# A change to a kernel

A Trainium2 kernel in Tile. Each change is traced through the code before it is run; then its result is given, and at the end why.

## The kernel

This version passes the check below. Parts that the changes do not touch are left out, as marked.

~~~python
from contextlib import ExitStack
import concourse.bass as bass
import concourse.tile as tile
from concourse import mybir
from concourse.masks import make_identity
from concourse._compat import with_exitstack
F32 = mybir.dt.float32
BF16 = mybir.dt.bfloat16
I32 = mybir.dt.int32
I16 = mybir.dt.int16
AF = mybir.ActivationFunctionType
ALU = mybir.AluOpType
AX = mybir.AxisListType
PSUM = bass.MemoryType.PSUM
DRAM = bass.MemoryType.DRAM
P = 128
C = 256
H = W = 32
N = H * W
HALF = N // 2
NT = N // P
EPS = 1e-5
NH, KD, HD = 16, 16, 64
DH, HID = NH * HD, 1024
PW = W + 1
PF = 1152
NCH = PF // P
TR = PW * PW
CORNERS = [(0, 0), (0, 1), (1, 0), (1, 1)]
CB = 64
K2 = 9
G3, GC = 4, 32
GK = G3 * K2
# ... lines 34 to 37 left out
QP = N // 4
# ... lines 39 to 44 left out
COL, NCOL = {}, 0
for _name, _n in _COLS:
    COL[_name] = NCOL
    NCOL += _n
BN_L1A, BN_L1B, BN_L1C, BN_L3A, BN_L3B = 0, 1, 2, 4, 5
def interior(flat, rows=H, row0=0):
    o = (row0 + 1) * PW
    return flat[:, o : o + rows * PW].rearrange("c (r w) -> c r w", w=PW)[:, :, 1 : W + 1]
def tap(flat, t, rows, row0):
    o = (row0 + t // 3) * PW + t % 3
    return flat[:, o : o + rows * PW].rearrange("c (r w) -> c r w", w=PW)[:, :, 0:W]
def window(flat, sx, sy, rows=H, row0=0):
    o = (row0 + sy) * VW + sx
    return flat[:, o : o + rows * VW].rearrange("c (r w) -> c r w", w=VW)[:, :, 0:W]
def pixels(ap):
    return ap.rearrange("c (r w) -> c r w", w=W)
@with_exitstack
def conv_seq_kernel(ctx: ExitStack, tc: tile.TileContext, d: dict, out: bass.AP):
    nc = tc.nc
    x_in = d["x"]
    B = x_in.shape[0]
    const = ctx.enter_context(tc.tile_pool(name="const", bufs=1))
    dram = ctx.enter_context(tc.tile_pool(name="dram", bufs=1, space=DRAM))
    x = const.tile([P, 2, B, N], F32, name="x")
    for b in range(B):
        nc.sync.dma_start(x[:, :, b, :], x_in[b].rearrange("(t p) h w -> p t (h w)", p=P))
    ident = const.tile([P, P], F32, name="ident")
    make_identity(nc, ident)
    eps = const.tile([P, 1], F32, name="eps")
    nc.vector.memset(eps, EPS)
    vec = const.tile([P, NCOL], F32, name="vec")
    nc.scalar.dma_start(vec, d["vec"])
    def col(name, i=0, n=1, p=P):
        o = COL[name] + i
        return vec[:p, o : o + n]
    bn_s = const.tile([P, 7], F32, name="bn_s")
    bn_t = const.tile([P, 7], F32, name="bn_t")
    nc.scalar.activation(bn_s, col("bn_v", 0, 7), AF.Sqrt, bias=eps)
    nc.vector.reciprocal(bn_s, bn_s)
    nc.vector.tensor_mul(bn_s, bn_s, col("bn_g", 0, 7))
    nc.vector.tensor_mul(bn_t, bn_s, col("bn_m", 0, 7))
    nc.vector.tensor_sub(bn_t, col("bn_b", 0, 7), bn_t)
    shift_dcn = const.tile([P, 1], F32, name="shift_dcn")
    nc.vector.tensor_mul(shift_dcn, bn_s[:, BN_L1B : BN_L1B + 1], col("dcn_b"))
    nc.vector.tensor_add(shift_dcn, shift_dcn, bn_t[:, BN_L1B : BN_L1B + 1])
    shift_out = const.tile([P, 2], F32, name="shift_out")
    nc.vector.tensor_mul(shift_out, bn_s[:, BN_L3B : BN_L3B + 2], col("b_out", 0, 2))
    nc.vector.tensor_add(shift_out, shift_out, bn_t[:, BN_L3B : BN_L3B + 2])
    stats = const.tile([P, 3, 2, B * 2, 6], F32, name="stats")
    mv = const.tile([P, 3, 2, 2], F32, name="mv")
    def batch_norm(i, gamma, beta, pre=None):
        for t in range(2):
            nc.vector.bn_aggr(mv[:, i, t, :], stats[:, i, t, :, :].rearrange("p n s -> p (n s)"))
        mean, var = mv[:, i, :, 0], mv[:, i, :, 1]
        s = const.tile([P, 2], F32, name=f"norm_s{i}")
        t_ = const.tile([P, 2], F32, name=f"norm_t{i}")
        if pre is not None:
            nc.vector.tensor_mul(var, var, pre)
            nc.vector.tensor_mul(var, var, pre)
            nc.vector.tensor_mul(mean, mean, pre)
        nc.scalar.activation(s, var, AF.Sqrt, bias=eps)
        nc.vector.reciprocal(s, s)
        nc.vector.tensor_mul(s, s, gamma)
        nc.vector.tensor_mul(t_, mean, s)
        nc.vector.tensor_sub(t_, beta, t_)
# ... lines 110 to 115 stand in the diff
        wk = w.tile([P, 2, 256], F32, name="wk")
        for dst, name in ((wq, "wqT"), (wk, "wkT")):
# ... lines 118 to 124 stand in the diff
        bv = w.tile([P, 8], F32, name="bv")
        nc.scalar.dma_start(bv, d["bv"].rearrange("(t p) -> p t", p=P))
        bq4 = w.tile([P, 2], F32, name="bq4")
        bk = w.tile([P, 2], F32, name="bk")
        for dst, name in ((bq4, "bq"), (bk, "bk")):
            for c in range(4):
                src = d["vec"][:, COL[name] + c : COL[name] + c + 1].rearrange("(n r) o -> n r o", r=32)
                for j in range(4):
                    r0 = (c % 2) * 64 + j * KD
                    nc.scalar.dma_start(dst[r0 : r0 + KD, c // 2 : c // 2 + 1], src[j, 0:KD, :])
        nc.vector.tensor_scalar_mul(bq4, bq4, 4.0)
        row16 = w.tile([P, 1], F32, name="row16")
        nc.vector.tensor_add(row16, ident[:, 16:17], ident[:, 48:49])
        nc.vector.tensor_add(row16, row16, ident[:, 80:81])
        nc.vector.tensor_add(row16, row16, ident[:, 112:113])
        qs = [w.tile([P, N], F32, name=f"q{i}") for i in range(2)]
        ks = [w.tile([P, N], F32, name=f"k{i}") for i in range(2)]
        for i in range(2):
            nc.gpsimd.memset(qs[i], 0.0)
            nc.vector.tensor_copy(ks[i], row16.to_broadcast([P, N]))
        ones = w.tile([P, HD], F32, name="ones_a")
        nc.vector.memset(ones, 1.0)
        yp = s0.enter_context(tc.tile_pool(name="a_y", bufs=1))
        qp = s0.enter_context(tc.tile_pool(name="a_q", bufs=1))
        vp = s0.enter_context(tc.tile_pool(name="a_v", bufs=2))
        op = s0.enter_context(tc.tile_pool(name="a_o", bufs=4))
        ep = s0.enter_context(tc.tile_pool(name="a_e", bufs=6))
        ap = s0.enter_context(tc.tile_pool(name="a_t", bufs=4))
        sp = s0.enter_context(tc.tile_pool(name="a_s", bufs=2))
        ps_s = s0.enter_context(tc.tile_pool(name="ps_s", bufs=3, space=PSUM))
        ps_p = s0.enter_context(tc.tile_pool(name="ps_p", bufs=3, space=PSUM))
        ps_v = s0.enter_context(tc.tile_pool(name="ps_v", bufs=2, space=PSUM))
        for b in range(B):
# ... lines 158 to 160 left out
        s1, t1 = batch_norm(0, col("g1", 0, 2), col("b1", 0, 2))
        def bank():
            return ps_p.tile([P, 512], F32, name="pb")
        bpv = w.tile([P, 2], F32, name="bpv")
        for t in range(2):
            ps = bank()
            for i in range(8):
                nc.tensor.matmul(ps[:, 0:1], wp[:, i, t * P : (t + 1) * P], bv[:, i : i + 1], start=i == 0, stop=i == 7)
            nc.vector.tensor_add(bpv[:, t : t + 1], ps[:, 0:1], col("bp", t))
        ys, qus, vss, outs = {}, {}, {}, {}
        def normed(b, t):
            if t == 0:
                ys[b] = yp.tile([P, 2, N], F32, name="y")
            nc.vector.tensor_scalar(ys[b][:, t, :], x[:, t, b, :], s1[:, t : t + 1], t1[:, t : t + 1], ALU.mult, ALU.add)
        def project_qk(b, g2, i):
            if i == 0:
                qus[b, g2] = [qp.tile([P, N], F32, name=n) for n in ("qu", "ku")]
            which, h = ((0, 0), (1, 0), (1, 1), (0, 1))[i]
            wt, scale, bias = ((wq, 4.0, bq4), (wk, 1.0, bk))[which]
            cols = slice(h * HALF, (h + 1) * HALF)
            ps = bank()
            for t in range(2):
                nc.tensor.matmul(ps, wt[:, t, g2 * P : (g2 + 1) * P], ys[b][:, t, cols], start=t == 0, stop=t == 1)
            nc.scalar.activation(qus[b, g2][which][:, cols], ps, AF.Identity, bias=bias[:, g2 : g2 + 1], scale=scale)
        def spread(b, g):
            for u, dst in zip(qus[b, g // 2], (qs[g % 2], ks[g % 2])):
                for j in range(4):
                    r0 = (g % 2) * 64 + j * KD
                    nc.sync.dma_start(dst[32 * j : 32 * j + KD, :], u[r0 : r0 + KD, :])
        def project_v(b, g, i):
            if i == 0:
                vss[b, g] = vp.tile([P, NT, 256], F32, name="v")
            ps = bank()
            for mt in (2 * i, 2 * i + 1):
                for t in range(2):
                    nc.tensor.matmul(
                        ps[:, (mt % 2) * 256 : (mt % 2 + 1) * 256], ys[b][:, t, mt * P : (mt + 1) * P],
                        wv[:, t, g * 256 : (g + 1) * 256], start=t == 0, stop=t == 1,
                    )
            nc.scalar.copy(vss[b, g][:, 2 * i : 2 * i + 2, :], ps.rearrange("p (m c) -> p m c", c=256))
        maxima = {}
        def score_max(m, j, s):
            b, g, h = m
            q, k = qs[g % 2], ks[g % 2]
            if m not in maxima:
                maxima[m] = sp.tile([P, 4, 4, 2], F32, name="pm")
            qt, kh = s // 2, s % 2
            ps = bank()
            r = slice(32 * j, 32 * j + KD)
# ... lines 210 to 212 left out
        def enter_max(m):
            b, g, h = m
            nm = sp.tile([P, 32], F32, name="nm")
            nc.vector.memset(nm[:, 16:32], 0.0)
            nc.vector.tensor_reduce(
                nm[:, 0:16].rearrange("p (j q) -> p j q", q=4), maxima.pop(m).rearrange("p q j k -> p j q k"), AX.X, ALU.max, negate=True
            )
            line = sp.tile([32, P], F32, name="line")
# ... lines 221 to 225 left out
        es = {}
        def exps(m, kt, j):
            b, g, h = m
            q, k = qs[g % 2], ks[g % 2]
            if j % 2 == 0:
                es[m, kt, j // 2] = ep.tile([P, 2, HALF], F32, name="e")
            ps = ps_s.tile([P, HALF], F32, name="sc")
            r = slice(32 * j, 32 * j + 32)
            nc.tensor.matmul(ps, k[r, kt * P : (kt + 1) * P], q[r, h * HALF : (h + 1) * HALF], start=True, stop=True)
            nc.scalar.activation(es[m, kt, j // 2][:, j % 2, :], ps, AF.Exp)
        avs, sums = {}, {}
        def attend(m, kt, pair):
            b, g, h = m
            if kt == 0:
                avs[m, pair] = ps_v.tile([P, HALF], F32, name="av")
            av, e = avs[m, pair], es[m, kt, pair]
            for i in range(2):
                j = 2 * pair + i
                nc.tensor.matmul(
# ... lines 245 to 255 stand in the diff
                nc.scalar.copy(outs[b, g, pair][:, h * HALF : (h + 1) * HALF], avs.pop((m, pair)))
        rows = {}
        def total(m, pair):
            ps = bank()
            for i in range(2):
# ... lines 261 to 266 stand in the diff
        def scale(m, pair):
            b, g, h = m
            o = outs[b, g, pair][:, h * HALF : (h + 1) * HALF]
            nc.gpsimd.tensor_mul(o, rows.pop((m, pair)), o)
        def add_projected(b, g, t, h):
            ps = bank()
            for i in range(2):
# ... lines 274 to 278 left out
            if g == 0:
                nc.vector.scalar_tensor_tensor(xs, ps, bpv[:, t : t + 1], xs, ALU.add, ALU.add)
# ... lines 281 to 284 left out
        groups = [(b, g) for b in range(B) for g in range(4)]
        blocks = [(b, g, h) for b, g in groups for h in range(2)]
        nblk = len(blocks)
# ... lines 288 to 290 left out
        def plan(step, half, f, *args):
            work.setdefault((step, half), []).append(lambda: f(*args))
        for n, m in enumerate(blocks):
            b, g, h = m
            t0 = n * NT
            i = groups.index((b, g)) + 1
            nxt = groups[i] if i < len(groups) else None
            if nxt and h == 0:
                if nxt[1] % 2 == 0:
                    for i in range(4):
                        plan(t0 + i // 2, i % 2, project_qk, nxt[0], nxt[1] // 2, i)
                plan(t0 + (2 if nxt[1] % 2 == 0 else 0), 0, spread, *nxt)
# ... lines 303 to 319 stand in the diff
            for pair in range(2):
                for e in range(2):
                    if 0 <= t + 1 < steps:
                        exps(blocks[ne[0]], ne[1], 2 * pair + e)
                    if nm[0] < nblk:
                        score_max(blocks[nm[0]], 2 * (1 - pair) + e, nm[1])
                if 0 <= t < steps:
                    attend(blocks[t // NT], t % NT, pair)
                for f in work.pop((t, pair), ()):
                    f()
        with tc.manual_schedule(engines={mybir.EngineType.PE, mybir.EngineType.Activation, mybir.EngineType.DVE, mybir.EngineType.Pool}):
            for t in range(2):
                normed(0, t)
            for i in range(4):
                project_qk(0, 0, i)
            spread(0, 0)
            for i in range(4):
                project_v(0, 0, i)
            for t in range(-AHEAD, steps + 2 * NT):
                step(t)
            assert not work
    acc_d = dram.tile([B, P, 2, N], I16, name="acc_d")
# ... lines 342 to 371 stand in the diff
        ws = w.tile([P, 2, 9, C], BF16, name="ws")
        xbs = [w.tile([P, 2, PF], BF16, name=f"xb{i}") for i in range(2)]
# ... lines 374 to 402 stand in the diff
            nc.scalar.activation(ws[:, t], wf, AF.Sign)
            nc.scalar.activation(wf, wf, AF.Abs)
            size = w.tile([P, C], F32, name=f"size{t}")
            nc.vector.tensor_reduce(size, wf.rearrange("p k o -> p o k"), AX.X, ALU.add)
            return size
        def scale_signs(sizes):
            ps = bank()
            for o in range(2):
                for t in range(2):
                    nc.tensor.matmul(ps[:, o : o + 1], sizes[t][:, o * P : (o + 1) * P], ones, start=t == 0, stop=t == 1)
            nc.vector.tensor_scalar_mul(scaling, ps[:, 0:2], 1.0 / (9 * C))
        hids = {}
# ... lines 415 to 423 stand in the diff
            ps = po.tile([P, HALF], F32, name="po")
            for ht in range(8):
                nc.tensor.matmul(ps, w2[:, ht, t * P : (t + 1) * P], hids[b, h, ht], start=ht == 0, stop=ht == 7)
            xs = x[:, t, b, h * HALF : (h + 1) * HALF]
            nc.vector.scalar_tensor_tensor(xs, ps, col("bb2", t), xs, ALU.add, ALU.add)
        def corners(pool, wpool, pos, mask, npts, order):
            shape = [P, NT, npts, 2]
            nc.vector.tensor_scalar(pos, pos, -1.0, float(H), ALU.max, ALU.min)
            near = pool.tile(shape, I32, name="near")
            nc.vector.tensor_copy(near, pos)
# ... lines 434 to 436 left out
            nc.vector.tensor_tensor(over, low, pos, ALU.is_gt)
            nc.vector.tensor_sub(low, low, over)
            nc.vector.tensor_scalar_min(low, low, float(H - 1))
            hi = over
            nc.vector.tensor_sub(hi, pos, low)
            lo = pos
            nc.vector.tensor_scalar(lo, hi, -1.0, 1.0, ALU.mult, ALU.add)
            iy, ix = order
            cell = pool.tile([P, NT, npts], F32, name="cell")
            nc.vector.scalar_tensor_tensor(cell, low[:, :, :, iy], float(PW), low[:, :, :, ix], ALU.mult, ALU.add)
            wts = wpool.tile([P, NT, npts, 4], F32, name="wts")
            wm = pool.tile([P, NT, npts], F32, name="wm")
            for dy, wy in ((0, lo), (1, hi)):
                nc.vector.tensor_mul(wm, wy[:, :, :, iy], mask)
# ... lines 451 to 453 left out
        def write_table(dst, v, shift):
            nc.sync.dma_start(dst[0 : P - shift], v[shift:P, 0, :])
            body = dst[P - shift : (NCH - 1) * P - shift]
            nc.sync.dma_start(body.rearrange("(t p) c -> p t c", p=P), v[:, 1 : NCH - 1, :])
            tail = (NCH - 1) * P - shift
            nc.sync.dma_start(dst[tail:TR], v[0 : TR - tail, NCH - 1, :])
        tables, offs, wtss, idxs, gs, sts, xcs = {}, {}, {}, {}, {}, {}, {}
        def reduced(b):
            ps = bank()
# ... lines 463 to 505 stand in the diff
        def gather(b, t):
            g = gp.tile([P, K2, 4 * CB], F32, name="g")
            for k in range(K2):
                nc.gpsimd.indirect_dma_start(
                    out=g[:, k, :], out_offset=None, in_=tables[b],
                    in_offset=bass.IndirectOffsetOnAxis(ap=idxs[b][:, t, k : k + 1], axis=0),
# ... lines 512 to 550 stand in the diff
            h2 = h2s[b]
            pss = [bank() for _ in range(2)]
            for h in range(2):
                r = slice(h * CB, (h + 1) * CB)
                nc.tensor.matmul(pss[h], c3[r, t * P : (t + 1) * P], h2[r, :], start=True, stop=True)
            i = BN_L1C + t
            for h in range(2):
                xs = x[:, t, b, h * HALF : (h + 1) * HALF]
                nc.vector.scalar_tensor_tensor(xs, pss[h], bn_s[:, i : i + 1], xs, ALU.mult, ALU.add)
            xs = x[:, t, b, :]
            nc.scalar.activation(xs, xs, AF.Relu, bias=bn_t[:, i : i + 1])
        def sign(b):
# ... lines 563 to 569 stand in the diff
                    nc.tensor.matmul(
                        ps, ws[:, t, k, o * P : (o + 1) * P], tap(xbs[b % 2][:, t, :], k, H // 2, h * H // 2),
                        start=n == 0, stop=n == 17,
# ... lines 573 to 611 stand in the diff
    with ExitStack() as s3_:
        w = s3_.enter_context(tc.tile_pool(name="d_w", bufs=1))
        wc = w.tile([P, 2, 9, P], F32, name="wc")
        nc.sync.dma_start(wc, d["l3_wcv1"].rearrange("(t p) k o -> p t k o", p=P))
        winp = w.tile([P, P], F32, name="winp")
        nc.sync.dma_start(winp, d["l3_winp"])
        wout = w.tile([P, C], F32, name="wout")
        nc.sync.dma_start(wout, d["l3_wout"])
        binp = w.tile([P, 1], F32, name="binp")
        nc.sync.dma_start(binp, d["l3_binp"].unsqueeze(1))
# ... lines 622 to 627 left out
        for src, dst in ((wom0, wom), (bom0, bom)):
            for i in range(2):
                nc.vector.tensor_copy(
                    dst[:, i * GK : (i + 1) * GK].rearrange("p (k g) -> p g k", g=G3),
                    src[:, i : 2 * GK : 2].rearrange("p (g k) -> p g k", k=K2),
                )
            nc.vector.tensor_copy(
                dst[:, 2 * GK :].rearrange("p (k g) -> p g k", g=G3), src[:, 2 * GK :].rearrange("p (g k) -> p g k", k=K2),
            )
        center = w.tile([P, P], F32, name="center")
        nc.vector.tensor_scalar_add(center, ident, -1.0 / P)
# ... lines 639 to 643 left out
        nc.vector.tensor_copy(identb, ident)
        xpad = w.tile([P, 2, PF], F32, name="xpad")
        nc.gpsimd.memset(xpad, 0.0)
        h3s = [w.tile([P, PF], F32, name=f"h3_{i}") for i in range(2)]
# ... lines 648 to 650 left out
        largest = w.tile([P, B], F32, name="largest")
        sb = s3_.enter_context(tc.tile_pool(name="d_sb", bufs=2))
        one = s3_.enter_context(tc.tile_pool(name="d_one", bufs=1))
        gp = s3_.enter_context(tc.tile_pool(name="d_g", bufs=4))
        pp = s3_.enter_context(tc.tile_pool(name="d_ps", bufs=2, space=PSUM))
        pw = s3_.enter_context(tc.tile_pool(name="d_pw", bufs=2, space=PSUM))
        pa = s3_.enter_context(tc.tile_pool(name="d_pa", bufs=1, space=PSUM))
        def bank3():
            return pp.tile([P, 512], F32, name="ps")
        group = w.tile([P, G3], F32, name="group")
        nc.vector.tensor_reduce(group, ident.rearrange("p (g c) -> p g c", c=GC), AX.X, ALU.add)
        sel = w.tile([SR, SB, P], BF16, name="sel")
        for s in range(SB):
            spread = sb.tile([P, SB, 3, G3], F32, name="spread")
            nc.vector.memset(spread, 0.0)
            nc.vector.tensor_copy(spread[:, s], group.unsqueeze(1).to_broadcast([P, 3, G3]))
            ps = bank3()
            nc.tensor.transpose(ps[:SR, :P], spread.rearrange("p s q g -> p (s q g)"), ident)
            nc.vector.tensor_copy(sel[:, s, :], ps[:SR, :P])
        def front(b):
            ac = sb.tile([P, 2, N], I16, name="ac")
            nc.sync.dma_start(ac, acc_d[b])
            for t in range(2):
                xs = x[:, t, b, :]
                nc.vector.scalar_tensor_tensor(xs, ac[:, t, :], s3[:, t : t + 1], xs, ALU.mult, ALU.add)
                nc.vector.tensor_scalar_add(xs, xs, t3[:, t : t + 1])
                nc.scalar.copy(interior(xpad[:, t, :]), pixels(xs))
            h3, v3 = h3s[b % 2], v3s[b % 2]
            for h in range(2):
                ps = bank3()
                n = 0
                for t in range(2):
                    for k in range(9):
                        nc.tensor.matmul(
                            ps, wc[:, t, k, :], tap(xpad[:, t, :], k, H // 2, h * H // 2), start=n == 0, stop=n == 17,
                        )
                        n += 1
                nc.scalar.activation(
                    interior(h3, H // 2, h * H // 2), pixels(ps), AF.Silu,
                    bias=bn_t[:, BN_L3A : BN_L3A + 1], scale=bn_s[:, BN_L3A : BN_L3A + 1],
                )
            for h in range(2):
# ... lines 693 to 704 stand in the diff
                ps = bank3()
                nc.tensor.matmul(ps, center, dw[:, cols], start=True, stop=True)
                nc.scalar.copy(ce[:, cols], ps)
                nc.scalar.activation(sq[:, cols], ps, AF.Square)
            ps = bank3()
            for j in range(4):
                nc.tensor.matmul(ps[32 * j : 32 * j + 32, :QP], mean_w, sq[:, j * QP : (j + 1) * QP], start=True, stop=True)
            rs = one.tile([P, QP], F32, name="rs")
            nc.scalar.activation(rs, ps[:, :QP], AF.Sqrt, bias=eps)
            nc.vector.reciprocal(rs, rs)
            for j in range(4):
                ps = bank3()
                nc.tensor.matmul(ps[:, :QP], ones3[32 * j : 32 * j + 1, :], rs[32 * j : 32 * j + 1, :], start=True, stop=True)
                cols = slice(j * QP, (j + 1) * QP)
                nc.vector.tensor_mul(ce[:, cols], ps[:, :QP], ce[:, cols])
            ge = dw
            nc.scalar.activation(ge, ce, AF.Gelu, bias=col("ln_b"), scale=col("ln_g"))
            om = one.tile([P, NT, 3 * GK], F32, name="om")
            for h in range(2):
# ... lines 724 to 728 left out
                nc.vector.tensor_add(
                    om[:, 4 * h : 4 * h + 4, :], ps[:, :432].rearrange("p (t o) -> p t o", o=108),
                    bom.unsqueeze(1).to_broadcast([P, 4, 108]),
                )
            off = om[:, :, : 2 * GK]
            hat = one.tile([P, 3, NT, 2 * GK], F32, name="hat")
            nc.scalar.activation(hat[:, 0], off, AF.Relu, scale=-1.0)
            nc.scalar.activation(hat[:, 2], off, AF.Relu)
            nc.scalar.activation(hat[:, 1], off, AF.Abs)
            nc.vector.tensor_reduce(largest[:, b : b + 1], hat[:, 1].rearrange("p t o -> p (t o)"), AX.X, ALU.max)
            nc.vector.tensor_scalar(hat[:, 1], hat[:, 1], -1.0, 1.0, ALU.mult, ALU.add)
            mt = om[:, :, 2 * GK :].rearrange("p t (k g) -> p t k g", g=G3)
            top = one.tile([P, NT, G3], F32, name="top")
            mask = one.tile([P, NT, GK], F32, name="mask")
            mk = mask.rearrange("p t (k g) -> p t k g", g=G3)
            tb = top.unsqueeze(2).to_broadcast([P, NT, K2, G3])
            nc.vector.tensor_reduce(top, mt.rearrange("p t k g -> p t g k"), AX.X, ALU.max)
            nc.vector.tensor_sub(mk, mt, tb)
            nc.scalar.activation(mask, mask, AF.Exp)
            nc.vector.tensor_reduce(top, mk.rearrange("p t k g -> p t g k"), AX.X, ALU.add)
            nc.vector.reciprocal(top, top)
            nc.vector.tensor_mul(mk, mk, tb)
            ws = one.tile([P, NT, 5, 5 * G3], F32, name="ws")
            nc.vector.memset(ws, 0.0)
            mx = one.tile([P, 3, NT, GK], F32, name="mx")
            nc.vector.tensor_mul(mx, hat[:, :, :, :GK], mask.unsqueeze(1).to_broadcast([P, 3, NT, GK]))
            for i in range(3):
                pt = one.tile([P, 3, NT, GK], F32, name="pt", bufs=2)
                nc.vector.tensor_mul(pt, hat[:, :, :, GK:], mx[:, i].unsqueeze(1).to_broadcast([P, 3, NT, GK]))
# ... lines 758 to 760 left out
            parts = one.tile([P, NT, 25, 3, G3], BF16, name="parts")
# ... lines 762 to 770 left out
                ps = pp.tile([P, N], BF16, name="ps")
# ... lines 772 to 775 left out
        def back(b, v3, wT):
            acc = pa.tile([P, N], F32, name="acc")
            part = sb.tile([P, N], F32, name="part")
            on_pe = [s for s in range(25) if s % 5 in (1, 3)]
            on_pool = [s for s in range(25) if s not in on_pe]
            held = None
            for s in range(25):
                i, r = divmod(s, SB)
                k = SR if i < 2 else 300 - 2 * SR
                ps = pw.tile([P, N], F32, name="pw")
                for h in range(2):
                    cols = slice(h * HALF, (h + 1) * HALF)
# ... lines 788 to 790 left out
                if s in on_pe:
                    for h in range(2):
                        cols = slice(h * HALF, (h + 1) * HALF)
                        nc.tensor.matmul(acc[:, cols], ident, pr[:, cols], start=s == on_pe[0], stop=s == on_pe[-1])
                elif s == on_pool[0]:
                    held = pr
# ... lines 797 to 801 left out
            for h in range(2):
                cols = slice(h * HALF, (h + 1) * HALF)
# ... lines 804 to 812 left out
        for b in range(B):
            nxt = front(b + 1) if b + 1 < B else None
# ... lines 815 to 818 left out
        ps = bank3()
# ... lines 820 to 825 left out
    with tc.If(nc.values_load(flag[0:1, 0:1]) > 0):
        with ExitStack() as s3_:
# ... lines 828 to 842 left out
            grid = w.tile([P, NT, GK, 2], F32, name="grid3")
# ... lines 844 to 853 left out
            sb = s3_.enter_context(tc.tile_pool(name="d_sb", bufs=2))
            one = s3_.enter_context(tc.tile_pool(name="d_one", bufs=1))
# ... lines 856 to 858 left out
                return pp.tile([P, 512], F32, name="ps")
            def l3_front(b):
# ... lines 861 to 863 left out
                for h in range(2):
# ... lines 865 to 872 left out
                    nc.scalar.activation(
                        interior(h3, H // 2, h * H // 2), pixels(ps), AF.Silu,
                        bias=bn_t[:, BN_L3A : BN_L3A + 1], scale=bn_s[:, BN_L3A : BN_L3A + 1],
                    )
                v = sb.tile([P, NCH, P], F32, name="v3")
                for c0 in range(0, NCH, 4):
                    c1_ = min(c0 + 4, NCH)
                    ps = bank3()
                    for ch in range(c0, c1_):
                        dst = ps[:, (ch - c0) * P : (ch - c0 + 1) * P]
# ... lines 883 to 885 left out
                table = dram.tile([G3 * TR, 4 * GC], F32, name=f"table3_{b}")
# ... lines 887 to 889 left out
                dw = one.tile([P, N], F32, name="dw")
# ... lines 891 to 895 left out
                for h in range(2):
                    cols = slice(h * HALF, (h + 1) * HALF)
# ... lines 898 to 919 left out
                mask = one.tile([P, NT, GK], F32, name="mask")
# ... lines 921 to 933 left out
                pos = one.tile([P, NT, GK, 2], F32, name="pos")
# ... lines 935 to 939 left out
            def l3_back(b, table, idx, wts):
                for h in range(2):
                    psT = bank3()
                    for tt in range(4):
                        t = 4 * h + tt
                        o = sb.tile([P, G3, GC], F32, name="o")
                        for g in range(G3):
# ... lines 947 to 952 left out
                            gv = gt.rearrange("p k (q c) -> p (k q) c", c=GC)
                            wt = wts[:, t, g * K2 : (g + 1) * K2, :].rearrange("p k q -> p (k q)")
# ... lines 955 to 974 left out
def _layout(inputs):
# ... lines 976 to 986 left out
    def cols(a, n):
# ... lines 988 to 1040 left out
~~~

## The check

Each version is built for the chip and then run in the instruction-level simulator with its race detector on. The run must end, and the outputs must be finite and agree with the reference within bounds. A version can fail by a data race, a semaphore race, a deadlock, NaN or inf, wrong values, a read of memory that it has not written, or a refusal by the build. The simulator fills memory that was never written with NaN and refuses most reads of bytes that still belong to an earlier tile. Tile gives a tile its slot at its first write; tiles of one tag take their slots in the order in which the code first writes them, while other ready work may be reordered; a deadlock over slots is found when the kernel is built.

## Change 1, to the kernel above

~~~diff
--- before.py
+++ after.py
@@ -110,6 +110,7 @@
         if pre is not None:
             nc.vector.tensor_mul(s, s, pre)
         return s, t_
+    wide = const.tile([P, 2, HID], F32, name="wide")
     with ExitStack() as s0:
         w = s0.enter_context(tc.tile_pool(name="a_w", bufs=1))
         wq = w.tile([P, 2, 256], F32, name="wq")
@@ -118,7 +119,7 @@
             src = d[name].rearrange("(t p) (n r) -> p t n r", p=P, r=32)
             for t in range(2):
                 nc.sync.dma_start(dst[:, t, :].rearrange("p (n r) -> p n r", r=KD), src[:, t, :, 0:KD])
-        wv = w.tile([P, 2, DH], F32, name="wv")
+        wv = wide
         nc.sync.dma_start(wv, d["wvT"].rearrange("(t p) o -> p t o", p=P))
         wp = w.tile([P, 8, C], F32, name="wp")
         nc.sync.dma_start(wp, d["wpT"].rearrange("(t p) o -> p t o", p=P))
@@ -245,11 +246,12 @@
                     av[i * HD : (i + 1) * HD, :], vss[b, g][:, kt, j * HD : (j + 1) * HD], e[:, i, :],
                     start=kt == 0, stop=kt == NT - 1,
                 )
+            eng = nc.vector if m == blocks[-1] and pair else nc.gpsimd
             if kt == 1:
                 sums[m, pair] = ap.tile([P, 2, HALF], F32, name="esum")
-                nc.gpsimd.tensor_add(sums[m, pair], es.pop((m, 0, pair)), es.pop((m, 1, pair)))
+                eng.tensor_add(sums[m, pair], es.pop((m, 0, pair)), es.pop((m, 1, pair)))
             elif kt > 1:
-                nc.gpsimd.tensor_add(sums[m, pair], sums[m, pair], es.pop((m, kt, pair)))
+                eng.tensor_add(sums[m, pair], sums[m, pair], es.pop((m, kt, pair)))
             if kt == NT - 1:
                 if h == 0:
                     outs[b, g, pair] = op.tile([P, N], F32, name="o")
@@ -261,6 +263,14 @@
                 nc.tensor.matmul(ps[i * HD : (i + 1) * HD, :], ones, sums[m, pair][:, i, :], start=True, stop=True)
             rows[m, pair] = sp.tile([P, HALF], F32, name="r")
             nc.scalar.copy(rows[m, pair], ps)
+        def total_at_once(m, pair):
+            ps = bank()
+            for i in range(2):
+                nc.tensor.matmul(ps[i * HD : (i + 1) * HD, :], ones, sums[m, pair][:, i, :], start=True, stop=True)
+            rows[m, pair] = sp.tile([P, HALF], F32, name="r")
+            for i in range(4):
+                cols = slice(i * P, (i + 1) * P)
+                nc.vector.reciprocal(rows[m, pair][:, cols], ps[:, cols])
         def invert(m, pair, i):
             r = rows[m, pair][:, i * P : (i + 1) * P]
             nc.vector.reciprocal(r, r)
@@ -303,17 +313,24 @@
             if nxt:
                 for i in range(2):
                     plan(t0 + 4 + i, 0, project_v, *nxt, 2 * h + i)
+                if h == 1 and nxt == groups[-1]:
+                    plan(t0 + 6, 0, nc.sync.dma_start, wide, d["w1T"].rearrange("(t p) o -> p t o", p=P))
                 if h == 1 and nxt[1] == 3 and nxt[0] + 1 < B:
                     for t in range(2):
                         plan(t0 + 6 + t, 0, normed, nxt[0] + 1, t)
             t1_ = t0 + NT
             for pair in range(2):
-                plan(t1_ + 2 + pair, 0, total, m, pair)
-                for i in range(4):
-                    plan(t1_ + 3 + pair + i // 2, i % 2, invert, m, pair, i)
+                if m == blocks[-1]:
+                    plan(t1_, 0, total_at_once, m, pair)
+                else:
+                    plan(t1_ + 2 + pair, 0, total, m, pair)
+                    for i in range(4):
+                        plan(t1_ + 3 + pair + i // 2, i % 2, invert, m, pair, i)
                 plan(t1_ + 5 + pair, 0, scale, m, pair)
             for t in range(2):
                 plan(t1_ + (7, 10)[t], 1, add_projected, b, g, t, h)
+            if m == blocks[-1]:
+                plan(t1_ + 1, 0, nc.scalar.activation, w.tile([P, 1], F32, name="root"), eps, AF.Sqrt)
             plan(t1_ - AHEAD, 0, enter_max, m)
         def step(t):
             ne, nm = divmod(t + 1, NT), divmod(t + AHEAD, NT)
@@ -342,30 +359,34 @@
     scaling = const.tile([P, 2], F32, name="scaling")
     with ExitStack() as s1_:
         w = s1_.enter_context(tc.tile_pool(name="b_w", bufs=1))
-        w1 = w.tile([P, 2, HID], F32, name="w1")
-        nc.sync.dma_start(w1, d["w1T"].rearrange("(t p) o -> p t o", p=P))
+        w1 = wide
         w2 = w.tile([P, 8, C], F32, name="w2")
         nc.sync.dma_start(w2, d["w2T"].rearrange("(t p) o -> p t o", p=P))
         c1 = w.tile([P, 2, CB], F32, name="c1")
         nc.sync.dma_start(c1, d["l1_w1T"].rearrange("(t p) o -> p t o", p=P))
-        woff = w.tile([CB, 9, 32], F32, name="woff")
+        woff = w.tile([P, 6, 32], F32, name="woff")
         nc.gpsimd.memset(woff, 0.0)
-        nc.sync.dma_start(woff[:, :, 0:27], d["l1_woff"])
-        boff = w.tile([CB, 1], F32, name="boff")
+        for ky in range(3):
+            for h in range(2):
+                nc.sync.dma_start(woff[h * CB : (h + 1) * CB, ky, 0:27], d["l1_woff"][:, 3 * ky + h, :])
+        nc.sync.dma_start(woff[0:CB, 3:6, 0:27], d["l1_woff"][:, 2:9:3, :])
+        boff = w.tile([P, 1], F32, name="boff")
         nc.gpsimd.memset(boff, 0.0)
+        for i in range(4):
+            nc.sync.dma_start(boff[32 * i : 32 * i + 27, :], d["vec"][0:27, COL["boff"] : COL["boff"] + 1])
         c3 = w.tile([P, C], F32, name="c3")
         twice = w.tile([P, 4], F32, name="twice")
         for h in range(2):
             nc.sync.dma_start(c3[h * CB : (h + 1) * CB, :], d["l1_w3T"])
-            nc.sync.dma_start(boff[32 * h : 32 * h + 27, :], d["vec"][0:27, COL["boff"] : COL["boff"] + 1])
             for i, (src, j) in enumerate(((bn_s, BN_L1A), (bn_t, BN_L1A), (bn_s, BN_L1B), (shift_dcn, 0))):
                 nc.scalar.copy(twice[h * CB : (h + 1) * CB, i : i + 1], src[:CB, j : j + 1])
         wd = w.tile([P, 5, CB], F32, name="wd")
         nc.sync.dma_start(wd[:, 0:4, :], d["l1_w2"][0:512].rearrange("(t p) o -> p t o", p=P))
-        nc.sync.dma_start(wd[0:CB, 4, :], d["l1_w2"][512:576])
+        for h in range(2):
+            nc.sync.dma_start(wd[h * CB : (h + 1) * CB, 4, :], d["l1_w2"][512:576])
         grid = w.tile([P, NT, K2, 2], F32, name="grid1")
         nc.sync.dma_start(grid, d["grid1"])
-        h1 = w.tile([CB, PF], F32, name="h1")
+        h1 = w.tile([P, PF], F32, name="h1")
         nc.gpsimd.memset(h1, 0.0)
         ones = w.tile([P, 1], F32, name="ones")
         nc.vector.memset(ones, 1.0)
@@ -374,29 +395,23 @@
         for t in xbs:
             nc.gpsimd.memset(t, 0.0)
         sb = s1_.enter_context(tc.tile_pool(name="b_sb", bufs=2))
-        hp = s1_.enter_context(tc.tile_pool(name="b_h", bufs=12))
+        hp = s1_.enter_context(tc.tile_pool(name="b_h", bufs=10))
         one = s1_.enter_context(tc.tile_pool(name="b_one", bufs=1))
         gp = s1_.enter_context(tc.tile_pool(name="b_g", bufs=3))
         pm = s1_.enter_context(tc.tile_pool(name="b_pm", bufs=2, space=PSUM))
         po = s1_.enter_context(tc.tile_pool(name="b_po", bufs=1, space=PSUM))
         pl = s1_.enter_context(tc.tile_pool(name="b_pl", bufs=3, space=PSUM))
-        px = s1_.enter_context(tc.tile_pool(name="b_px", bufs=1, space=PSUM))
+        pw = s1_.enter_context(tc.tile_pool(name="b_pw", bufs=1, space=PSUM))
         pc = s1_.enter_context(tc.tile_pool(name="b_pc", bufs=1, space=PSUM))
         def bank():
             return pl.tile([P, 512], F32, name="pl")
-        def fold_norm():
-            s2, t2 = batch_norm(1, col("g2", 0, 2), col("b2", 0, 2))
-            ps = bank()
-            for ht in range(8):
-                for t in range(2):
-                    nc.tensor.matmul(
-                        ps[:, ht : ht + 1], w1[:, t, ht * P : (ht + 1) * P], t2[:, t : t + 1], start=t == 0, stop=t == 1,
-                    )
-            bb1 = w.tile([P, 8], F32, name="bb1")
-            nc.vector.tensor_add(bb1, ps[:, 0:8], col("bb1", 0, 8))
-            for t in range(2):
-                nc.vector.tensor_scalar_mul(w1[:, t, :], w1[:, t, :], s2[:, t : t + 1])
-            return bb1
+        near_p = pw.tile([P, 512], F32, name="near_p")
+        ys = {}
+        def normed(b, h):
+            ys[b, h] = sb.tile([P, 2, HALF], F32, name="y")
+            cols = slice(h * HALF, (h + 1) * HALF)
+            for t in range(2):
+                nc.vector.tensor_scalar(ys[b, h][:, t, :], x[:, t, b, cols], s2[:, t : t + 1], t2[:, t : t + 1], ALU.mult, ALU.add)
         def signs(t):
             wf = gp.tile([P, 9, C], F32, name="g")
             nc.sync.dma_start(wf, d["l2_w"][t * P : (t + 1) * P])
@@ -415,9 +430,9 @@
         def hidden(b, h, ht):
             ps = pm.tile([P, HALF], F32, name="pm")
             for t in range(2):
-                nc.tensor.matmul(ps, w1[:, t, ht * P : (ht + 1) * P], x[:, t, b, h * HALF : (h + 1) * HALF], start=t == 0, stop=t == 1)
+                nc.tensor.matmul(ps, w1[:, t, ht * P : (ht + 1) * P], ys[b, h][:, t, :], start=t == 0, stop=t == 1)
             hh = hp.tile([P, HALF], F32, name="hid")
-            nc.scalar.activation(hh, ps, AF.Relu, bias=bb1[:, ht : ht + 1])
+            nc.scalar.activation(hh, ps, AF.Relu, bias=col("bb1", ht))
             nc.vector.tensor_scalar_min(hh, hh, 6.0)
             hids[b, h, ht] = hh
         def mlp_out(b, h, t):
@@ -463,43 +478,45 @@
             for t in range(2):
                 for h in range(2):
                     nc.tensor.matmul(ps[h * CB : (h + 1) * CB, :], c1[:, t, :], x[:, t, b, h * HALF : (h + 1) * HALF], start=t == 0, stop=t == 1)
-            for h in range(2):
-                r = slice(h * CB, (h + 1) * CB)
-                nc.scalar.activation(
-                    interior(h1, H // 2, h * H // 2), pixels(ps[r, :]), AF.Relu, bias=twice[r, 1:2], scale=twice[r, 0:1],
-                )
+            for s in range(2):
+                for h in range(2):
+                    r = slice(h * CB, (h + 1) * CB)
+                    o = (h * H // 2 + 1) * PW - s
+                    dst = h1[s * CB : (s + 1) * CB, o : o + H // 2 * PW].rearrange("c (r w) -> c r w", w=PW)[:, :, 1 : W + 1]
+                    nc.scalar.activation(dst, pixels(ps[r, :]), AF.Relu, bias=twice[r, 1:2], scale=twice[r, 0:1])
         def table(b):
             v = one.tile([P, NCH, CB], F32, name="v1")
             for c0, c1_ in ((0, 8), (8, NCH)):
                 ps = bank()
                 for ch in range(c0, c1_):
-                    nc.tensor.transpose(ps[:, (ch - c0) * CB : (ch - c0 + 1) * CB], h1[:, ch * P : (ch + 1) * P], ident[:CB, :CB])
+                    nc.tensor.transpose(ps[:, (ch - c0) * CB : (ch - c0 + 1) * CB], h1[:CB, ch * P : (ch + 1) * P], ident[:CB, :CB])
                 nc.scalar.copy(v[:, c0:c1_, :].rearrange("p a c -> p (a c)"), ps[:, : (c1_ - c0) * CB])
             tables[b] = dram.tile([TR, 4 * CB], F32, name=f"table1_{b}")
             for i, (dy, dx) in enumerate(CORNERS):
                 write_table(tables[b][:, i * CB : (i + 1) * CB], v, dy * PW + dx)
         def offsets(b):
-            offc = one.tile([CB, HALF], F32, name="offc")
-            ps = bank()
-            for k in range(9):
-                for h in range(2):
+            offc = one.tile([P, QP], F32, name="offc")
+            ps = bank()
+            for i in range(6):
+                r = P if i < 3 else CB
+                for q in range(4):
                     nc.tensor.matmul(
-                        ps[32 * h : 32 * h + 32, :], woff[:, k, :], tap(h1, k, H // 2, h * H // 2), start=k == 0, stop=k == 8,
+                        ps[32 * q : 32 * q + 32, :QP], woff[:r, i, :], tap(h1[:r, :], 3 * (i % 3) + (0 if i < 3 else 2), H // 4, q * H // 4),
+                        start=i == 0, stop=i == 5,
                     )
-            nc.scalar.activation(offc, ps[:CB, :], AF.Identity, bias=boff)
+            nc.scalar.activation(offc, ps[:, :QP], AF.Identity, bias=boff)
             offs[b] = offc
         def places(b):
             offc = offs.pop(b)
             ps = bank()
-            for t in range(4):
-                nc.tensor.transpose(ps[:, t * CB : (t + 1) * CB], offc[:, t * P : (t + 1) * P], ident[:CB, :CB])
+            for i in range(2):
+                nc.tensor.transpose(ps[:, i * P : (i + 1) * P], offc[:, i * P : (i + 1) * P], ident)
             mask = one.tile([P, NT, K2], F32, name="mask")
             pos = one.tile([P, NT, K2, 2], F32, name="pos")
-            for h in range(2):
-                off = ps[:, : 4 * CB].rearrange("p (t o) -> p t o", o=CB)[:, :, 32 * h : 32 * h + 27]
-                ts = slice(4 * h, 4 * h + 4)
-                nc.scalar.activation(mask[:, ts, :], off[:, :, 18:27], AF.Sigmoid)
-                nc.vector.tensor_add(pos[:, ts], off[:, :, 0:18].rearrange("p t (k i) -> p t k i", i=2), grid[:, ts])
+            for i in range(2):
+                off = ps[:, i * P : (i + 1) * P].rearrange("p (q o) -> p q o", o=32)
+                nc.scalar.activation(mask[:, i::2, :], off[:, :, 18:27], AF.Sigmoid)
+                nc.vector.tensor_add(pos[:, i::2], off[:, :, 0:18].rearrange("p q (k i) -> p q k i", i=2), grid[:, i::2])
             cell, wtss[b] = corners(one, sb, pos, mask, K2, (0, 1))
             idxs[b] = sb.tile([P, NT, K2], I32, name="idx")
             nc.vector.tensor_scalar_add(idxs[b], cell, float(PW + 1))
@@ -512,39 +529,49 @@
                 )
             gs[b, t] = g
         samps = {}
-        def sample(b, t):
-            g = gs.pop((b, t))
-            gv = g.rearrange("p k (q c) -> p (k q) c", c=CB)
-            wt = wtss[b][:, t].rearrange("p k q -> p (k q)").unsqueeze(2).to_broadcast([P, K2 * 4, CB])
-            nc.vector.tensor_mul(gv, gv, wt)
-            nc.vector.tensor_add(g[:, :, 0 : 2 * CB], g[:, :, 0 : 2 * CB], g[:, :, 2 * CB :])
-            s = sb.tile([P, K2, CB], F32, name="samp")
-            nc.vector.tensor_add(s, g[:, :, 0:CB], g[:, :, CB : 2 * CB])
-            samps[b, t] = s
-        def turn(b, t):
-            sf = samps.pop((b, t)).rearrange("p k c -> p (k c)")
-            if t == 0:
-                sts[b] = one.tile([P, 5, N], F32, name="st")
-            st = sts[b]
-            ps = bank()
-            for i in range(4):
-                nc.tensor.transpose(ps[:, i * P : (i + 1) * P], sf[:, i * P : (i + 1) * P], ident)
-            if t % 4 == 0:
-                xcs[b] = px.tile([P, HALF], F32, name="px")
-            nc.tensor.transpose(xcs[b][:CB, (t % 4) * P : (t % 4 + 1) * P], sf[:, 512:576], ident)
-            nc.scalar.copy(st[:, 0:4, t * P : (t + 1) * P], ps.rearrange("p (i n) -> p i n", n=P))
-            if t % 4 == 3:
-                nc.scalar.copy(st[:CB, 4, (t // 4) * HALF : (t // 4 + 1) * HALF], xcs.pop(b)[:CB, :])
+        def near_weights(b, t):
+            nc.scalar.copy(near_p[:, t % 2 * 36 : t % 2 * 36 + 36], wtss[b][:, t].rearrange("p k q -> p (k q)"))
+        def sample(b, t, part):
+            k0, k1 = ((0, 5), (5, 9))[part]
+            n = k1 - k0
+            if t % 2 == 0 and part == 0:
+                samps[b] = sb.tile([P, 2, K2, CB], F32, name="samp")
+            g = gs[b, t]
+            wt = near_p[:, t % 2 * 36 : t % 2 * 36 + 36].rearrange("p (k q) -> p k q", q=4)
+            s = samps[b][:, t % 2, k0:k1, :]
+            held = near_p[:, 72 : 72 + n * CB].rearrange("p (k c) -> p k c", c=CB)
+            for q in range(4):
+                nc.vector.tensor_mul(
+                    held if q else s, g[:, k0:k1, q * CB : (q + 1) * CB], wt[:, k0:k1, q : q + 1].to_broadcast([P, n, CB]),
+                )
+                if q:
+                    nc.vector.tensor_add(s, s, held)
+            if part == 1:
+                gs.pop((b, t))
+        def turn(b, u):
+            sf = samps.pop(b).rearrange("p t k c -> p t (k c)")
+            if u == 0:
+                sts[b] = one.tile([P, 4, N], F32, name="st"), one.tile([P, HALF], F32, name="st8")
+            st, st8 = sts[b]
+            last = bank()
+            r8 = slice(u // 2 * CB, (u // 2 + 1) * CB)
+            for j in range(2):
+                t = 2 * u + j
+                ps = bank()
+                for i in range(4):
+                    nc.tensor.transpose(ps[:, i * P : (i + 1) * P], sf[:, j, i * P : (i + 1) * P], ident)
+                nc.tensor.transpose(last[:CB, j * P : (j + 1) * P], sf[:, j, 512:576], ident)
+                nc.scalar.copy(st[:, 0:4, t * P : (t + 1) * P], ps.rearrange("p (i n) -> p i n", n=P))
+            nc.scalar.copy(st8[r8, u % 2 * 2 * P : (u % 2 + 1) * 2 * P], last[:CB, 0 : 2 * P])
         h2s = {}
         def contract(b):
-            st = sts.pop(b)
+            st, st8 = sts.pop(b)
             ps = bank()
             for i in range(5):
-                r = P if i < 4 else CB
                 for h in range(2):
-                    nc.tensor.matmul(
-                        ps[h * CB : (h + 1) * CB, :], wd[:r, i, :], st[:r, i, h * HALF : (h + 1) * HALF], start=i == 0, stop=i == 4,
-                    )
+                    r = slice(0, P) if i < 4 else slice(h * CB, (h + 1) * CB)
+                    v = st[:, i, h * HALF : (h + 1) * HALF] if i < 4 else st8[r, :]
+                    nc.tensor.matmul(ps[h * CB : (h + 1) * CB, :], wd[r, i, :], v, start=i == 0, stop=i == 4)
             h2s[b] = one.tile([P, HALF], F32, name="h2")
             nc.scalar.activation(h2s[b], ps, AF.Relu, bias=twice[:, 3:4], scale=twice[:, 2:3])
         def expand(b, t):
@@ -563,7 +590,7 @@
             for t in range(2):
                 nc.scalar.activation(interior(xbs[b % 2][:, t, :]), pixels(x[:, t, b, :]), AF.Sign)
         def convolve(b, o, h):
-            ps = pc.tile([P, HALF], F32, name="pc")
+            ps = pc.tile([P, HALF], F32, name="pc") if b < B - 1 or h == 0 else bank()
             n = 0
             for t in range(2):
                 for k in range(9):
@@ -573,39 +600,54 @@
                     )
                     n += 1
             nc.vector.bn_stats(stats[:, 2, o, 2 * b + h, :], ps)
-            ac = sb.tile([P, HALF], I16, name="ac", bufs=3)
+            ac = sb.tile([P, HALF], I16, name="ac")
             nc.scalar.copy(ac, ps)
             nc.sync.dma_start(acc_d[b, :, o, h * HALF : (h + 1) * HALF], ac)
-        PERIOD = 102.0
         pieces = []
         def at(time, f, *args):
             pieces.append((time, len(pieces), lambda: f(*args)))
+        GATHER = 92.5
         for b in range(B):
-            t0 = b * PERIOD
+            t0, f = (67.0 * b, 1.0) if b < 2 else (135 + 96.5 * (b - 2), 1.35)
+            if b:
+                at(t0 - 8, normed, b, 0)
+                at(t0 + f * 16, normed, b, 1)
             for i in range(8):
-                at(t0 + 3.5 * i, hidden, b, 0, i)
-                at(t0 + 28 + 3.5 * i, hidden, b, 1, i)
-            for t in range(2):
-                at(t0 + 34 + 7 * t, mlp_out, b, 0, t)
-                at(t0 + 60 + 4 * t, mlp_out, b, 1, t)
-            at(t0 + 69, reduced, b)
-            at(t0 + 72, offsets, b)
-            at(t0 + 74, table, b)
-            at(t0 + 77, places, b)
+                at(t0 + f * 2.8 * i, hidden, b, 0, i)
+                at(t0 + f * (22.4 + 2.8 * i if i < 2 else 31 + 2.5 * i), hidden, b, 1, i)
+            for t in range(2):
+                at(t0 + f * (27 + 5 * t), mlp_out, b, 0, t)
+                at(t0 + f * (50 + 4 * t), mlp_out, b, 1, t)
+            t1 = t0 + f * 57
+            at(t1, reduced, b)
+            at(t1 + 2.5, table, b)
+            at(t1 + 3, offsets, b)
+            at(t1 + 6, places, b)
+            g0 = 72 + GATHER * b
             for t in range(NT):
-                at(t0 + 80 + 0.01 * t, gather, b, t)
-                at(t0 + 106 + 12.8 * t, sample, b, t)
-                at(t0 + 115 + 12.8 * t, turn, b, t)
-            at(t0 + 207, contract, b)
-            for t in range(2):
-                at(t0 + 212 + 4 * t, expand, b, t)
-            at(t0 + 217, sign, b)
+                at(t1 + 7 + 0.01 * t, gather, b, t)
+                ts = g0 + GATHER / NT * (t + 1) + 4
+                at(ts - 2, near_weights, b, t)
+                at(ts, sample, b, t, 0)
+                at(ts + 3.5, sample, b, t, 1)
+                if t % 2:
+                    at(ts + 9, turn, b, t // 2)
+            g1 = g0 + GATHER + 4
+            at(g1 + 11, contract, b)
+            for t in range(2):
+                at(g1 + 14 + 4 * t, expand, b, t)
+            tc0, dt = (345 + 105 * b, 20) if b < 4 else (705 + 30 * (b - 4), 7) if b < B - 1 else (g1 + 24, 4)
+            at(tc0 - 3, sign, b)
             for i, (o, h) in enumerate(((0, 0), (0, 1), (1, 0), (1, 1))):
-                at(t0 + 226 + (20 if b < B - 1 else 4) * i, convolve, b, o, h)
+                at(tc0 + dt * i, convolve, b, o, h)
         with tc.manual_schedule(engines={mybir.EngineType.PE, mybir.EngineType.Activation, mybir.EngineType.DVE, mybir.EngineType.Pool}):
-            bb1 = fold_norm()
-            sizes = [signs(t) for t in range(2)]
-            at(50.0, scale_signs, sizes)
+            s2, t2 = batch_norm(1, col("g2", 0, 2), col("b2", 0, 2))
+            for h in range(2):
+                normed(0, h)
+            sizes = []
+            for t in range(2):
+                at(24.0 + 8 * t, lambda t=t: sizes.append(signs(t)))
+            at(50.0, lambda: scale_signs(sizes))
             for _, _, f in sorted(pieces, key=lambda p: p[:2]):
                 f()
         s3, t3 = batch_norm(2, col("gamma", 0, 2), col("beta", 0, 2), pre=scaling)
@@ -693,12 +735,12 @@
                 ps = bank3()
                 nc.tensor.matmul(ps, winp, tap(h3, 4, H // 2, h * H // 2), start=True, stop=True)
                 nc.scalar.activation(window(v3, 2, 2, H // 2, h * H // 2), pixels(ps), AF.Identity, bias=binp)
-            dw = one.tile([P, N], F32, name="dw")
+            dw = wide[:, 0, :]
             dwv = pixels(dw)
             nc.vector.tensor_scalar(dwv, tap(h3, 0, H, 0), col("w_dw", 0), col("b_dw"), ALU.mult, ALU.add)
             for k in range(1, 9):
                 nc.vector.scalar_tensor_tensor(dwv, tap(h3, k, H, 0), col("w_dw", k), dwv, ALU.mult, ALU.add)
-            ce = one.tile([P, N], F32, name="ce")
+            ce = wide[:, 1, :]
             sq = one.tile([P, N], F32, name="sq")
             for h in range(2):
                 cols = slice(h * HALF, (h + 1) * HALF)
~~~

### Trace

1. Hunks in order.
- Const tile `wide` [P,2,1024] F32, 8 KiB; `wv` becomes `wide`.
- `attend`: the last block's pair 1 sums on VectorE.
- `total_at_once`: matmuls, then reciprocals straight from PSUM into tag "r".
- `plan`: w1T loaded into `wide`; last block's plan shortened; an added Sqrt into `root`.
- Stage b: `w1 = wide`; `woff`, `boff`, `h1` on 128 partitions; `wd` slot 4 duplicated; hp 12 to 10; px replaced by pw with `near_p`.
- `normed`/`hidden`: `y` tiles (tag "y", 2 slots) replace the folded norm.
- `reduced`, `offsets`, `places`: shifted second copy, paired taps.
- `sample`, `turn`, `contract`: weights in PSUM, `samp` pairs, `st8`.
- `convolve`, times: some bank() use, `ac` 2 slots, new schedule.
- Stage d: `dw`, `ce` are halves of `wide`.

2. Does the w1T load overwrite `wv` too early? For the last group, `project_v` is planned at t0+4 and t0+5 with arguments 2h+i; h=1 supplies 2 and 3, the last reads. The load is at t0+6 in the same block, so it is traced after those matmuls and gets the write-after-read dependency. DH = HID = 1024, so shapes agree.

3. Last block: t1_ equals the end of the attention steps. `total_at_once` runs there after `attend` at t1_-1. Tag "r" has 2 slots; the preceding block's `scale` runs at steps-3 and steps-2, so both have their last readers in code before the new writes. `scale` at t1_+5 and +6 finds `rows`. VectorE reads one PSUM operand. The loop reaches t1_+15 while the latest plan is t1_+10, so `assert not work` holds. `root` is only written; `eps` was set at the start.

4. `y` slots. `normed(b,0)` is at t0-8; with b=1 that is 59, and `hidden(0,0,7)` is at 19.6. `normed(1,1)` is at 83; `hidden(0,1,7)` at 48.5. For b=3: 223.5 and 253.1 against 161.5 and 200.5. Each read follows its write: `hidden(b,1,0)` at 22.4f, `normed(b,1)` at 16f. Half 1 of x is changed only by `mlp_out(b,1,·)` at 50f. Using y for x supplies both s2 and t2, so plain `col("bb1", ht)` is the right bias.

5. Do ten `hid` slots deadlock under the fixed order? Eight tiles of half 0 plus half-1 tiles 0 and 1 (22.4, 25.2) make ten. Tile 2 of half 1 is at 36f; `mlp_out(b,0,1)`, last reader of the oldest eight, is at 32f. The next batch starts at 67 against `mlp_out(b,1,1)` at 54, and at 96.5 against 72.9 with f=1.35. Order closes it.

6. `offsets`. The s=1 copy starts at `(h * H // 2 + 1) * PW - s`, so the upper partition at flat p holds h1[p+1]. Tap 3ky therefore reads kx=0 below and kx=1 above; `woff` loads 3ky+h there. i=3..5 take `[:, 2:9:3]` with tap 3ky+2 on 64 rows. Last trip: offset (24+2)*33+2 = 860, plus 264 = 1124, within 1152. Shifted pads come from the memset. Each q writes its own quadrant, all 32 rows, so `start` flags do not interfere.

7. `places`: quarter q has 256 pixels, so transpose i gives tile 2q+i; `mask[:, i::2]` and `grid[:, i::2]` have 4 entries each. Correct.

8. `near_p`: weights use columns 0..71, `held` ends at 72+5*64 = 392 of 512. Each VectorE instruction takes one PSUM tensor: `wt` with SBUF `g`, or `held` with SBUF `s`. The Trainium skill's PSUM page allows one such input and 4-byte writes. Could the ScalarE copy collide with VectorE in that bank? Both access one tile, and Tile serializes same-bank accesses of two engines. PSUM pools: 2+1+3+1+1 = 8 banks. `near_weights` at ts-2 precedes its reads at ts and ts+3.5.

9. Gather slots: three "g" slots, `signs` at 24 and 32 precede the first gather at 64. Pool may block on a slot, but its release is `sample` on VectorE, which needs no later Pool instruction. Creation precedes use: b=1 gathers at 131, first sample 180; b=2 at 219 against 273. `wtss[2]` is written at about 218; `near_weights(0,7)` is at 166.5.

10. `turn`: one `last` and two `ps` fill three "pl" slots, freed by ScalarE copies in the same order. `samps.pop` at ts+9 precedes the next pair at ts+11.56. u//2 selects the half and u%2 the 256-column block, which is what `contract` reads. The `st` slot: `contract(b)` at g1+11 precedes `turn(b+1,0)` at g1+32.

11. In `contract`, i=4 uses row tile 0 for h=0 and row tile 64 for h=1, in one bank. Do they collide? Outputs are partitions 0-63 and 64-127, different quadrants; the PSUM page measures the row-tile collision in one bank × quadrant, but also quotes AWS forbidding different row tiles in one bank outright. Not fully closed; values are right, since `wd` slot 4 is loaded in both halves.

12. `convolve`: sign(4) at 702 follows expand(4) at 556.5; sign(6) at 762 follows expand(6) at 741.5. For a b=7 that is not last, sign at 792 would precede expand at 834; B is not printed. With 8 images b=7 uses g1+24. `scale_signs` at 50 follows both `signs`.

13. Space in stage b: B, NCOL and several tiles are left out. With B=8, printed tiles give about 77 KB const, 37.6 w, 22.3 sb, 20.5 hp, 27.6 gp and 27 one: near 212.8 thousand bytes against about 208 KiB. Net growth is +8192 `y`, +4608 `samp`, -4096 hp, -2048 `st`, -1024 `ac`, -1024 `offc`, -384 `woff`: about 4.1 KiB. The exact total cannot be formed from the printed lines, so refusal stays possible.

14. Stage d: `dw` and `ce` are 1024-column views; the last w1 read is in stage b, and each is written before read.

15. No certain fault was found. The riskiest new access is `near_p`, shared by ScalarE and VectorE, closed by being one tile with one PSUM input per instruction. Leftover risks are the tight space sum (H) and the row tiles of `contract` (B). The forecast is a pass.

Verdict before the run: it passes the check (chance of passing: 77 in 100).

### Result

The version passed the check. It also gave the right result on a Trainium2 chip.

## Why change 1 passed

A near version deadlocked:

~~~text
DeadlockException: Deadlock detected!
Tile hid_22275 (needed by I-22276, InstActivation from kernel.py::435) is waiting for a slot of tag 'hid' (without tag= or offset=, a tile's tag is its name) of pool 'b_h' (bufs=10); all of that tag's slots are held by hid_22133, hid_22146, hid_22152, hid_22166, hid_22179, hid_22185, hid_22219, hid_22232, hid_22238, hid_22252.
Tile pl_22301 (needed by I-22302, InstMatmult from kernel.py::574) is waiting for a slot of tag 'pl' (without tag= or offset=, a tile's tag is its name) of pool 'b_pl' (bufs=3); all of that tag's slots are held by pl_22284, pl_22285, pl_22292.
[cut]
~~~

From that version to this one:

~~~diff
--- before.py
+++ after.py
@@ -561,7 +561,7 @@
                 for i in range(4):
                     nc.tensor.transpose(ps[:, i * P : (i + 1) * P], sf[:, j, i * P : (i + 1) * P], ident)
-                nc.tensor.transpose(last[r8, j * P : (j + 1) * P], sf[:, j, 512:576], ident)
+                nc.tensor.transpose(last[:CB, j * P : (j + 1) * P], sf[:, j, 512:576], ident)
                 nc.scalar.copy(st[:, 0:4, t * P : (t + 1) * P], ps.rearrange("p (i n) -> p i n", n=P))
-            nc.scalar.copy(st8[r8, u % 2 * 2 * P : (u % 2 + 1) * 2 * P], last[r8, 0 : 2 * P])
+            nc.scalar.copy(st8[r8, u % 2 * 2 * P : (u % 2 + 1) * 2 * P], last[:CB, 0 : 2 * P])
         h2s = {}
         def contract(b):
@@ -615,8 +615,8 @@
             for i in range(8):
                 at(t0 + f * 2.8 * i, hidden, b, 0, i)
-                at(t0 + f * (23 + 2.8 * i), hidden, b, 1, i)
-            for t in range(2):
-                at(t0 + f * (28 + 6 * t), mlp_out, b, 0, t)
-                at(t0 + f * (49 + 4 * t), mlp_out, b, 1, t)
+                at(t0 + f * (22.4 + 2.8 * i if i < 2 else 31 + 2.5 * i), hidden, b, 1, i)
+            for t in range(2):
+                at(t0 + f * (27 + 5 * t), mlp_out, b, 0, t)
+                at(t0 + f * (50 + 4 * t), mlp_out, b, 1, t)
             t1 = t0 + f * 57
             at(t1, reduced, b)
@@ -637,5 +637,5 @@
             for t in range(2):
                 at(g1 + 14 + 4 * t, expand, b, t)
-            tc0, dt = (345 + 105 * b, 26) if b < 4 else (705 + 30 * (b - 4), 7) if b < B - 1 else (g1 + 24, 4)
+            tc0, dt = (345 + 105 * b, 20) if b < 4 else (705 + 30 * (b - 4), 7) if b < B - 1 else (g1 + 24, 4)
             at(tc0 - 3, sign, b)
             for i, (o, h) in enumerate(((0, 0), (0, 1), (1, 0), (1, 1))):
~~~

The tightest place is `hp` with `bufs=10` under the fixed engine order. Half 0 of an image fills eight `hid` slots and half 1's tiles 0 and 1 fill the rest, so tile 2 needs a slot that only `mlp_out(b, 0, 1)`, the last reader of half 0, releases. Here tile 2 comes at 31 + 2.5*2 = 36f, after `mlp_out(b, 0, 1)` at 27 + 5 = 32f.

The near version had tile 2 at 23 + 5.6 = 28.6f and that reader at 34f. Its message shows ten `hid` tiles held, with an activation waiting for the eleventh, and three `pl` tiles held, with a matmul waiting. Counting lines from the near version's diff makes kernel.py::574 the matmul of `contract`.

The likely images are `hidden(2, 1, 2)` at 173.61, `turn(0, 3)` at 177.5, `contract(0)` at 179.5 and `mlp_out(2, 0, 1)` at 180.9. ScalarE stops at the activation, so the copies that free `turn`'s three banks never run. `contract` then blocks TensorE ahead of `mlp_out`.

In this version `mlp_out(2, 0, 1)` is at 178.2 and `hidden(2, 1, 2)` at 183.6. The order alone does not deadlock, because the reader is on TensorE and the waiting write on ScalarE. By these times the near version's images 0 and 1 had the same order (28.6 before 34) and got through. The deadlock also needs TensorE to block ahead of that reader on work that sits behind the waiting write, here on a tile of `pl` whose release sits there. If, for every tag involved, the releasing reader precedes, in the fixed order, the write that needs the slot, this is ruled out.

The trace in hindsight. The forecast was right. Step 5 decided it: tile 2 at 36f against the last reader at 32f.

Step 4, "changed only by `mlp_out(b,1,·)`", is false: `expand` also writes that half of x, later.

Step 10, "in the same order", is false: the first `ps` is written first, `last` second and the second `ps` third, but `last` is freed last. It also did not see that those copies can sit behind a blocked `hid` activation.

Step 13, "near 212.8 thousand", is false: its listed parts add up to 212.0. It rested on left-out lines and a guess of 8 images, as did the case of 8 in step 12.

The result settles step 13's space doubt for the build, and the chip run gave right values with step 11's row tiles.

To carry over. When a hand-timed schedule cuts a tag's slots, find the first write beyond the slot count and check that the last reader of the oldest tile comes earlier in the fixed order. Include other tags, such as `pl`, whose release sits behind that write on the same engine.
